# A change to a kernel

A Trainium2 kernel in Tile for eight cores. Each change is traced through the code before it is run; then its result is given, and at the end why.

## The inputs

From the reference program:

~~~python
kernel_name = 'mk_adaln_d1_jaxref_r8_0be8da'
~~~

The reference program's inputs, by name, type and shape, before any split over the cores:

~~~text
L0_attn_x: bfloat16 [8, 512, 128]
L0_attn_pre_norm_w: bfloat16 [128]
L0_attn_conv_w: bfloat16 [128, 1, 4]
L0_attn_conv_b: bfloat16 [128]
L0_attn_w_a: bfloat16 [128, 128]
L0_attn_w_i: bfloat16 [128, 128]
L0_attn_w_v: bfloat16 [128, 128]
L0_attn_out_proj_w: bfloat16 [128, 128]
L0_attn_decay_bias: bfloat16 [128]
L0_attn_ffn_norm_w: bfloat16 [128]
L0_attn_w_gate_up: bfloat16 [1024, 128]
L0_attn_w_down: bfloat16 [128, 512]
L0_ffn_gamma: bfloat16 [128]
L0_ffn_beta: bfloat16 [128]
L0_ffn_Wr: bfloat16 [128, 8]
L0_ffn_br: bfloat16 [8]
L0_ffn_W1: bfloat16 [8, 128, 512]
L0_ffn_b1: bfloat16 [8, 512]
L0_ffn_W2: bfloat16 [8, 512, 128]
L0_ffn_b2: bfloat16 [8, 128]
L0_c: bfloat16 [8, 128]
L0_wmod: bfloat16 [128, 768]
~~~

## The kernel

This version passes the check below. Parts that the changes do not touch are left out, as marked.

~~~python
from contextlib import ExitStack
from concourse import mybir
from concourse.masks import make_identity
from concourse.replica_groups import PhysicalAddress, get_dma_mask_from_physical, logical_to_physical_core_id
F32 = mybir.dt.float32
BF = mybir.dt.bfloat16
ALU = mybir.AluOpType
ACT = mybir.ActivationFunctionType
AX = mybir.AxisListType
ET = mybir.EngineType
ALL = ("core_a", "core_b", "hbm")
LNEXP = "natural_log_exp_and_others"
def input_shard_spec():
    return {"L0_attn_x": (ALL, None, None), "L0_c": (ALL, None)}
def kernel(tc, ins, outs):
    nc = tc.nc
    pe, act, dve, pool, sp = nc.tensor, nc.scalar, nc.vector, nc.gpsimd, nc.sync
    out = outs[0]
    g = lambda k: ins[k][(slice(None),) * len(ins[k].shape)]
    with ExitStack() as es:
        sb = es.enter_context(tc.sbuf_pool(name="sb", bufs=1))
        ps = es.enter_context(tc.psum_pool(name="ps", bufs=1))
        def S(shape, dt, name):
            return sb.tile(shape, dt, name=name)
        def bank(tag, bufs, shape=(128, 512), dt=F32):
            return ps.tile(list(shape), dt, name=tag, tag=tag, bufs=bufs)
        W = lambda: bank("w", 4)
# ... lines 28 to 54 stand in the diff
        load(wo[:], g("L0_attn_out_proj_w"))
        wgu = S([128, 2, 4, 128], BF, "wgu")
        load(wgu[:], g("L0_attn_w_gate_up").rearrange("(h p c) d -> p h c d", h=2, c=4))
        fnw = col("L0_attn_ffn_norm_w")
        wd = S([128, 128, 4], BF, "wd")
        load(wd[:], g("L0_attn_w_down").rearrange("d (p c) -> d p c", c=4))
        w1 = S([128, 8, 128, 4], BF, "w1")
        w2 = S([128, 8, 4, 128], BF, "w2")
        b1 = S([128, 8, 4], BF, "b1")
        def load_w2(lo, hi):
            load(w2[:, lo:hi], g("L0_ffn_W2")[lo:hi].rearrange("e (p c) h -> p e c h", c=4))
        def load_w1(lo, hi):
            load(w1[:, lo:hi], g("L0_ffn_W1")[lo:hi].rearrange("e d (p c) -> d e p c", c=4))
        load_w2(0, 2)
        load(b1[:], g("L0_ffn_b1").rearrange("e (p c) -> p e c", c=4))
        bet = col("L0_ffn_beta")
        load_w1(0, 4)
        load_w1(4, 8)
        load_w2(2, 4)
        load_w2(4, 8)
        gam = col("L0_ffn_gamma")
        wr = S([128, 8], BF, "wr")
        load(wr[:], g("L0_ffn_Wr"))
        b2 = S([8, 128], BF, "b2")
# ... lines 79 to 85 stand in the diff
        dve.memset(junk[:], 0.0)
        ident = S([128, 128], BF, "ident")
        make_identity(nc, ident[:])
        identf = S([128, 128], F32, "identf")
        pool.tensor_copy(identf[:], ident[:])
        eln = S([128, 1], F32, "eln")
        dve.memset(eln[:], 1e-5)
        erm = S([128, 1], F32, "erm")
        dve.memset(erm[:], 1e-6)
        hnT = S([128, 515], BF, "hnT")
        dve.memset(hnT[:, 0:3], 0.0)
        tmask = S([32, 4], F32, "tmask")
        ones1 = S([1, 128], BF, "ones1")
        dve.memset(ones1[:], 1.0)
        mhalf = S([128, 2], F32, "mhalf")
        pool.memset(mhalf[:], -0.5)
        onesc = S([128, 256], F32, "onesc")
# ... lines 103 to 108 stand in the diff
        for ev in every:
            pool.memset(ev[:, 1:8], 0.0)
        def warm(n, cols=256):
            t_ = bank("jk", 1)
            for _ in range(n):
                pe.matmul(t_[:, 0:cols], om[:], junk[:, 0:cols], start=True, stop=True)
        warm(12)
        xs = lambda h, j: x_sb[:, h, j, :]
        mv = S([128, 2, 2, 2], F32, "mv")
        st = S([128, 2, 2, 6], F32, "st")
        lnv = S([128, 2, 2], F32, "lnv")
        rs = S([128, 2, 2], F32, "rs")
        z = S([128, 2, 2, 128], F32, "z")
        ce_ = S([128, 1], F32, "ce_")
        sc_ = S([128, 1], BF, "sc_")
        mod = S([128, 6], F32, "mod")
        sa, ca, ga, sb_, cb, gb = [mod[:, i:i + 1] for i in range(6)]
        def stats(h):
            for j in range(2):
                dve.bn_stats(st[:, h, j, :], xs(h, j))
            for j in range(2):
                dve.bn_aggr(mv[:, h, j, :], st[:, h, j, :])
        def rstd(h):
            act.activation(lnv[:, h], mv[:, h, :, 1], ACT.Ln, bias=eln[:])
# ... lines 133 to 143 stand in the diff
            zps[h] = W()
# ... lines 145 to 169 stand in the diff
            for j in range(2):
                pe.transpose(xtp[:, 256 * h + 128 * j:256 * h + 128 * j + 128], xs(h, j), ident[:])
        mp = W()
        mpb = bank("xo", 2)
        def modcol(i, o):
            one = i in (1, 4)
# ... lines 176 to 231 stand in the diff
        pool.tensor_scalar(sgn[:], sgn[:], -1.0, None, op0=ALU.add)
# ... lines 233 to 260 stand in the diff
        cs16 = S([128, 1], BF, "cs16")
        csm = S([128, 1], BF, "csm")
        De = S([128, 1], F32, "De")
        csg = S([128, 1], F32, "csg")
        a = S([128, 512], F32, "a")
        ig = S([128, 512], F32, "ig")
        iv = S([128, 512], F32, "iv")
        a2 = S([128, 512], F32, "a2")
        def gate(h, j, q, c0=0):
            for k in range(4):
                pe.matmul(q[:, c0:c0 + 256], wk[:, k, j, :], hnT[:, k + 256 * h:k + 256 * h + 256], start=(k == 0), stop=(k == 3))
            return q
        qa0 = gate(0, 1, W())
        qa1 = gate(1, 1, W())
# ... lines 275 to 290 stand in the diff
        act.activation(HV(a, 0), qa0[:, 0:256], ACT.Sigmoid, bias=bias[:, 1:2])
# ... lines 292 to 304 stand in the diff
        w = S([128, 512], F32, "w_")
        s_ = S([128, 512], F32, "s_")
        rec = S([128, 512], BF, "rec")
        def decay(h):
            for n in range(4):
                if h == 0 and n % 2 == 0:
                    dve.tensor_scalar(HV(ac, n // 2), HV(a, n // 2), 1e-10, None, op0=ALU.max)
                c0 = 256 * h + 64 * n
                dve.tensor_tensor_scan(cd[:, c0:c0 + 64], ac[:, c0:c0 + 64], onesc[:, 0:64], 1e10, op0=ALU.mult, op1=ALU.mult)
        decay(0)
# ... lines 315 to 320 stand in the diff
        wdT = S([128, 4, 128], BF, "wdT")
        wdTc = S([128, 4, 128], BF, "wdTc")
        wgp = [ps.tile([128, 512], BF, name="w", tag="w", bufs=4), ps.tile([128, 512], BF, name="xo", tag="xo", bufs=2)]
        wdp = bank("tr", 1)
# ... lines 325 to 337 stand in the diff
            dve.scalar_tensor_tensor(HV(s_, h), HV(w, h), 1e-4, HV(cd, h), op0=ALU.max, op1=ALU.mult)
        dve.tensor_tensor_scan(HV(rec, 0), HV(ac, 0), HV(s_, 0), 0.0, op0=ALU.mult, op1=ALU.add)
        dve.tensor_tensor_scan(HV(rec, 1), HV(ac, 1), HV(s_, 1), rec[:, 255:256], op0=ALU.mult, op1=ALU.add)
        w2g = S([128, 8, 4, 128], BF, "w2g")
        def scale_w2(es):
            for e in es:
                pool.tensor_tensor(w2g[:, e], w2[:, e], gbb.unsqueeze(1).to_broadcast([128, 4, 128]), op=ALU.mult)
        scale_w2(range(1))
        pool.tensor_copy(betB[:], bet[:].to_broadcast([128, 128]))
        pool.tensor_scalar(rb1[:], b1[:], 0.0, None, op0=ALU.max)
        scale_w2(range(1, 6))
        pool.tensor_copy(gamf[:], gam[:])
        pool.tensor_tensor(csg[:], csb[:], gamf[:], op=ALU.mult)
        sq2 = S([128, 512], BF, "sq2")
        hn2T = S([128, 512], BF, "hn2T")
        x1s, m2, xos = [], [], []
        def xo_pre(h):
            xo = bank("xo", 2)
            xos.append(xo)
            pe.matmul(xo[:, 0:256], dgaC[:], HV(hb, h), start=True, stop=False)
            pe.matmul(xo[:, 0:256], Cm[:], HV(xT, h), start=False, stop=False)
            pe.matmul(xo[:, 0:256], woT[:, 1], HV(rec, h), start=False, stop=False)
        gq = [None, None]
        def g_pre(h):
            q = gq[h] = W() if h else bank("jk", 1)
            pe.matmul(q[:, 0:256], Ng[:], HV(hb, h), start=True, stop=False)
            pe.matmul(q[:, 0:256], N0[:], HV(xT, h), start=False, stop=False)
            pe.matmul(q[:, 0:256], woT[:, 3], HV(rec, h), start=False, stop=False)
        tk = lambda ap, h, j: tj(HV(ap, h))[:, j, :]
        bs = [None]
        def bs_mm(h, lhs, rhs, stop=False):
            for j in range(2):
                t = 2 * h + j
                pe.matmul(bs[0][:, t * 128:(t + 1) * 128], lhs(j), rhs(j), start=False, stop=stop)
        for h in range(2):
            x1s.append(W())
            m2.append(W())
            pe.matmul(x1s[h][:, 0:256], ident[:], HV(hb, h), start=True, stop=False)
        b1ps = bank("jk", 1)
        b1v = b1ps[:, 0:32].rearrange("p (a b) -> p a b", a=8)
        pe.matmul(b1v, ident[:], b1[:], start=True, stop=False)
        def b1mm(es):
# ... lines 380 to 395 stand in the diff
                e, c = ces.pop(0)
                pe.matmul(cp[:, e:e + 1], w2g[:, e, c, :], rb1[:, e, c:c + 1], start=(c == 0), stop=(c == 3))
        rt = S([128, 4], F32, "rt")
        x1c = S([128, 512], F32, "x1c")
        def rms2_stats(h):
# ... lines 401 to 407 stand in the diff
            for c in range(2):
                pe.matmul(m2[h][:, 256 + 128 * c:384 + 128 * c], rt[:, 2 * h + c:2 * h + c + 1].to_broadcast([128, 128]), identf[:], start=True, stop=True)
# ... lines 410 to 434 stand in the diff
        dve.tensor_scalar(dgc[:], ident[:], gc[:], None, op0=ALU.mult)
        av = S([128, 4, 512], BF, "av")
        sq3 = S([128, 512], BF, "sq3")
        sqg = S([128, 512], BF, "sqg")
        gB = S([128, 512], BF, "gB")
        hcb = S([128, 512], BF, "hcb")
        zb = S([128, 512], BF, "zb")
        zgg = S([128, 512], F32, "zgg")
        xnT = S([128, 512], BF, "xnT")
        cmp = S([128, 2, 6, 2], F32, "cmp")
        hc, stb = xos, [None, None]
        def xo_down(h, cs):
            for c in cs:
                pe.matmul(xos[h][:, 0:256], wdTc[:, c, :], HV(av[:, c], h), start=False, stop=(c == 3))
        def g_down(h, cs):
            for c in cs:
                pe.matmul(gq[h][:, 0:256], wdN[:, c, :], HV(av[:, c], h), start=False, stop=(c == 3))
        slp = S([128, 2, 256], F32, "slp")
        def glu(h, c):
            gp = W()
            pe.matmul(gp[:, 0:256], wguT[:, 0, c, :], HV(hn2T, h), start=True, stop=True)
            pe.matmul(gp[:, 256:512], wguT[:, 1, c, :], HV(hn2T, h), start=True, stop=True)
            if (h, c) == (0, 0):
                act.activation(slp[:, 0], gp[:, 0:256], ACT.Silu)
                return gp
            sl = sb.tile([128, 256], F32, name="sl", tag="sl", bufs=4)
            act.activation(sl[:], gp[:, 0:256], ACT.Silu)
            dve.tensor_tensor(HV(av[:, c], h), sl[:], gp[:, 256:512], op=ALU.mult)
        gp0 = glu(0, 0)
        glu(0, 1)
        act.copy(slp[:, 1], gp0[:, 256:512])
        pool.tensor_tensor(HV(av[:, 0], 0), slp[:, 0], slp[:, 1], op=ALU.mult)
        glu(0, 2)
# ... lines 468 to 473 stand in the diff
        glu(1, 3)
        scale_w2(range(6, 8))
        dve.tensor_scalar(De[:], cp[:, 16:17], 0.5, 1e-5, op0=ALU.mult, op1=ALU.add)
        def b2_sq(h):
            act.activation(HV(sq3, h), hc[h][:, 0:256], ACT.Square)
            dve.tensor_copy(HV(gB, h), gq[h][:, 0:256])
            act.activation(HV(sqg, h), gq[h][:, 0:256], ACT.Square)
        def b2_stats(h):
            stb[h] = W()
            for i, (src, v) in enumerate(((sq3, om[:, 0:1]), (gB, csm[:]), (sqg, om[:, 0:1]))):
                for c in range(2):
                    k = 256 * h + 128 * c
                    pe.matmul(stb[h][:, 2 * i + c:2 * i + c + 1], src[:, k:k + 128], v, start=True, stop=True)
        def b2_rows(h, dst, k):
            for c in range(2):
                pe.matmul(dst[:, 128 * c:128 * c + 128], cmp[:, h, k, c:c + 1].to_broadcast([128, 128]), identf[:], start=True, stop=True)
        def b2_scales(h):
            A, r3, pB, t, v, r4 = [cmp[:, h, i] for i in range(6)]
            s = stb[h]
            dve.tensor_scalar(A, s[:, 0:2], 1e-5, None, op0=ALU.add)
            pool.tensor_tensor(r3, A, mhalf[:], op=ALU.pow)
            dve.reciprocal(pB, A)
            dve.tensor_tensor(pB, pB, s[:, 4:6], op=ALU.mult)
            dve.tensor_tensor(t, r3, s[:, 2:4], op=ALU.mult)
            dve.scalar_tensor_tensor(v, t, De[:], pB, op0=ALU.add, op1=ALU.add)
            b2_rows(h, s[:, 256:512], 1)
            pool.tensor_tensor(r4, v, mhalf[:], op=ALU.pow)
            dve.scalar_tensor_tensor(HV(zgg, h), HV(gB, h), gamf[:], s[:, 256:512], op0=ALU.mult, op1=ALU.mult)
        def b2_xn(h):
            p4 = W()
            b2_rows(h, p4[:, 0:256], 5)
            dve.scalar_tensor_tensor(HV(xnT, h), HV(zgg, h), csg[:], p4[:, 0:256], op0=ALU.add, op1=ALU.mult)
        def b2_z(h):
            dve.tensor_tensor(HV(zb, h), HV(hcb, h), stb[h][:, 256:512], op=ALU.mult)
        def bs_av(h, c0, c1):
            for c in range(c0, c1):
                bs_mm(h, lambda j: tk(av[:, c], h, j), lambda j: wdT[:, c, :])
        xo_down(0, range(4))
        g_down(0, range(4))
        b2_sq(0)
        xo_down(1, range(3))
        g_down(1, range(3))
        b2_stats(0)
        b2_scales(0)
        xo_down(1, (3,))
        g_down(1, (3,))
        b2_sq(1)
        act.copy(HV(hcb, 0), hc[0][:, 0:256])
        bs[0] = bank("jk", 1)
        pe.matmul(bs[0][:].rearrange("p (a b) -> p a b", a=4), om[:], sgb.unsqueeze(1).to_broadcast([128, 4, 128]), start=True, stop=False)
        bs_mm(0, lambda j: ident[:], lambda j: xs(0, j))
        b2_stats(1)
        bs_mm(1, lambda j: ident[:], lambda j: xs(1, j))
        act.copy(HV(hcb, 1), hc[1][:, 0:256])
        act.preload_act_table_set("exp_and_others")
        bs_av(0, 0, 4)
        b2_xn(0)
        b2_scales(1)
        pe.matmul(cp[:, 48:56], betB[:], wr[:], start=True, stop=True)
        pe.matmul(cp[:, 8:16], b2[:], ident[0:8, 0:8], start=True, stop=True)
        cemm(32)
        brb = S([128, 8], F32, "brb")
        ce = S([128, 8], F32, "ce")
        cb2 = S([128, 8], F32, "cb2")
        tot = S([128, 1], F32, "tot")
        ddT = S([128, 4, 8], F32, "ddT")
        dve.tensor_tensor(brb[:], cp[:, 48:56], br[:], op=ALU.add)
        b2_z(0)
        acc = S([128, 4, 128], F32, "acc")
        dd = S([32, 128], BF, "dd")
        ddd = S([32, 4, 128], BF, "ddd")
        lg = S([128, 4, 8], F32, "lg")
        t8 = S([128, 4, 8], F32, "t8")
        G = S([128, 4, 8], F32, "G")
        mk = S([128, 4, 8], F32, "mk")
        sm = S([128, 4], F32, "sm")
        GT = S([32, 128], BF, "GT")
        bc = lambda ap: ap.to_broadcast([128, 4, 8])
        lp = cp[:, 64:96]
        def logits(h):
# ... lines 554 to 556 left out
        def router(k):
            if k == 0:
                dve.tensor_tensor(lg[:], lp.rearrange("p (a b) -> p a b", a=4), brb[:].unsqueeze(1).to_broadcast([128, 4, 8]), op=ALU.add)
                for t in range(4):
                    dve.max(t8[:, t], lg[:, t])
            elif k == 1:
                dve.tensor_tensor(mk[:], lg[:], bc(t8[:, :, 1:2]), op=ALU.is_ge)
                dve.tensor_tensor(lg[:], lg[:], bc(t8[:, :, 0:1]), op=ALU.subtract)
            elif k == 2:
                act.activation(G[:], lg[:], ACT.Exp)
            elif k == 3:
                dve.reduce_sum(sm[:], G[:], axis=AX.X)
                dve.reciprocal(sm[:], sm[:])
                dve.tensor_tensor(G[:], G[:], mk[:], op=ALU.mult)
                dve.tensor_tensor(G[:], G[:], bc(sm[:].unsqueeze(2)), op=ALU.mult)
# ... lines 572 to 574 left out
        def up_(e, hs, on_dve=(2,), cs=range(4)):
            lo, hi = cols(hs)
            h1 = h1s[e] if e in h1s else sb.tile([128, 4, 512], BF, name="h1", tag="h1", bufs=4)
            for c in cs:
                q = W()
                pe.matmul(q[:, 0:hi - lo], w1[:, e, :, c], xnT[:, lo:hi], start=True, stop=True)
                if c in on_dve:
                    dve.tensor_scalar(h1[:, c, lo:hi], q[:, 0:hi - lo], b1f[:, e, c:c + 1], 0.0, op0=ALU.add, op1=ALU.max)
                else:
                    act.activation(h1[:, c, lo:hi], q[:, 0:hi - lo], ACT.Relu, bias=b1f[:, e, c:c + 1])
            h1s[e] = h1
        ys = {}
        def dn(e, ts, tag=None):
            h1 = h1s[e]
            if tag:
                ys[e] = bank(tag, 2 if tag == "xo" else 1)
# ... lines 591 to 595 left out
        def gating(e, hs):
            y = ys[e]
            for h in hs:
                for j in range(2):
                    t = 2 * h + j
                    dve.scalar_tensor_tensor(osb(t) if e == 7 else acc[:, t], y[:, t * 128:(t + 1) * 128], G[:, t, e:e + 1],
                                             acc[:, t], op0=ALU.mult, op1=ALU.add)
        H0, H1, HB = (0,), (1,), (0, 1)
        def gtr():
            gtp = cp[0:32, 256:384]
            pe.transpose(gtp, G[:].rearrange("p t e -> p (t e)"), identf[:])
            act.copy(GT[:], gtp)
        A, B = (0, 1), (2, 3)
        dve.tensor_copy(ce[:], cp[:, 0:8])
        dve.scalar_tensor_tensor(cb2[:], cp[:, 8:16], gb, ce[:], op0=ALU.mult, op1=ALU.add)
# ... lines 611 to 613 left out
        for h in range(2):
            bs_mm(h, lambda j: tk(hb, h, j), lambda j: dga[:])
            bs_mm(h, lambda j: tk(rec, h, j), lambda j: woT[:, 2])
# ... lines 617 to 620 left out
        for _ in range(6):
            pe.matmul(cp[:, 384:512], om[:], junk[:, 0:128], start=True, stop=True)
        logits(0)
        dve.reduce_sum(tot[:], cb2[:], axis=AX.X)
        dve.tensor_scalar(ddT[:], ce[:].unsqueeze(1).to_broadcast([128, 4, 8]), -1.0, tot[:], op0=ALU.mult, op1=ALU.add)
# ... lines 626 to 631 left out
        dn(0, (0,), "xo")
# ... lines 633 to 636 left out
        pe.transpose(cp[0:32, 128:256], ddT[:].rearrange("p t e -> p (t e)"), identf[:])
        dn(0, (2,))
        router(2)
        act.copy(dd[:], cp[0:32, 128:256])
        pool.tensor_tensor(ddd[:], dd[:].unsqueeze(1).to_broadcast([32, 4, 128]), tmask[:].unsqueeze(2).to_broadcast([32, 4, 128]), op=ALU.mult)
# ... lines 642 to 645 left out
        dn(1, (0,), "xo")
# ... lines 647 to 652 left out
        act.copy(acc[:].rearrange("p a b -> p (a b)"), bs[0][:])
# ... lines 654 to 657 left out
        tag = iter(("jk", "xo", "xo", "tr", "jk", "xo", "xo", "tr", "jk"))
# ... lines 659 to 697 left out
        for (a, b), ev in zip(pieces, every):
            for r0, r1 in ((0, 1), (1, 8)):
                sp.dma_start(out=out[r0:r1].rearrange("b (h p j) d -> p b h (j d)", h=2, j=2)[:, :, a // 2], in_=ev[:, r0:r1, :])
~~~

## The check

Each version is built for the chip and then run in the instruction-level simulator with its race detector on. The run must end, and the outputs must be finite and agree with the reference within bounds. A version can fail by a data race, a semaphore race, a deadlock, NaN or inf, wrong values, a read of memory that it has not written, or a refusal by the build. The simulator fills memory that was never written with NaN and refuses most reads of bytes that still belong to an earlier tile. Tile gives a tile its slot at its first write; tiles of one tag take their slots in the order in which the code first writes them, while other ready work may be reordered; a deadlock over slots is found when the kernel is built. The race detector takes semaphore waits and drains, with what follows from them, as order. Queue order serves between TensorE's matmuls and transposes, except in the row-tile case below; on another engine it does not order a compute instruction's write after an earlier compute instruction's read, whatever the distance. It also counts as data races, when nothing orders them, two engines on one PSUM bank and 32-partition quadrant, reads included; two matmuls from different row tiles of one tiling mode into one bank and quadrant; and two Pool instructions in which different Q7 cores both read or both write the same 16 partitions, the cores being counted from each operand's start partition. A wait on an engine's compute instruction covers its earlier compute instructions. Most reads of SBUF or PSUM bytes last written under another tensor's name are refused, padding included.

## Change 1, to the kernel above

~~~diff
--- before.py
+++ after.py
@@ -28,27 +28,28 @@
         TR = lambda: bank("tr", 1, (128, 512), BF)
         HV = lambda t_, h: t_[:, 256 * h:256 * h + 256]
         es.enter_context(tc.manual_schedule(engines={ET.PE, ET.Activation, ET.DVE, ET.Pool, ET.SP}))
-        def load(t_, src):
-            sp.dma_start(out=t_, in_=src)
-        def col(k):
+        def load(t_, src, q=sp):
+            q.dma_start(out=t_, in_=src)
+        def col(k, q=sp):
             t_ = S([128, 1], BF, "c_" + k)
             src = g(k)
-            load(t_[:], src.rearrange("a d -> d a") if len(src.shape) == 2 else src.rearrange("(d a) -> d a", a=1))
+            load(t_[:], src.rearrange("a d -> d a") if len(src.shape) == 2 else src.rearrange("(d a) -> d a", a=1), q)
             return t_
         x_sb = S([128, 2, 2, 128], BF, "x_sb")
         xv = g("L0_attn_x")[0].rearrange("(h p j) d -> p h j d", p=128, j=2)
         load(x_sb[:, 0], xv[:, 0])
         load(x_sb[:, 1], xv[:, 1])
-        cT = col("L0_c")
         wmod = S([128, 768], BF, "wmod")
-        load(wmod[:, 0:256], g("L0_wmod")[:, 0:256])
+        cw = S([128, 4], BF, "cw")
+        act.preload_act_table_set(LNEXP)
+        cT = col("L0_c", act)
+        load(wmod[:, 0:256], g("L0_wmod")[:, 0:256], act)
+        load(cw[:], g("L0_attn_conv_w").rearrange("d a k -> d (a k)"), act)
+        pnw = col("L0_attn_pre_norm_w", act)
         wq = S([128, 3, 128], BF, "wq")
         for i, k in enumerate(["L0_attn_w_v", "L0_attn_w_a", "L0_attn_w_i"]):
             load(wq[:, i, :], g(k))
         load(wmod[:, 256:768], g("L0_wmod")[:, 256:768])
-        cw = S([128, 4], BF, "cw")
-        load(cw[:], g("L0_attn_conv_w").rearrange("d a k -> d (a k)"))
-        pnw = col("L0_attn_pre_norm_w")
         cvb = col("L0_attn_conv_b")
         dcb = col("L0_attn_decay_bias")
         wo = S([128, 128], BF, "wo")
@@ -79,7 +80,6 @@
         load(b2[:], g("L0_ffn_b2"))
         br = S([128, 8], BF, "br")
         load(br[:], g("L0_ffn_br").rearrange("(a e) -> a e", a=1).to_broadcast([128, 8]))
-        act.preload_act_table_set(LNEXP)
         om = S([128, 128], BF, "om")
         dve.memset(om[:], 1.0 / 128)
         junk = S([128, 512], BF, "junk")
@@ -103,6 +103,8 @@
         pool.memset(onesc[:], 1.0)
         dve.reduce_sum(tmask[:], identf[0:32, 0:32].rearrange("p (t e) -> p t e", t=4), axis=AX.X)
         rb1 = S([128, 8, 4], BF, "rb1")
+        Cm = S([128, 128], BF, "Cm")
+        pool.tensor_tensor(Cm[:], ident[:], om[:], op=ALU.subtract)
         pieces = [(0, 2), (2, 4)]
         every = [S([128, 8, 128 * (b - a)], BF, f"every{a}") for a, b in pieces]
         osb = lambda t: next(ev[:, 0, 128 * (t - a):128 * (t - a) + 128] for ev, (a, b) in zip(every, pieces) if a <= t < b)
@@ -133,11 +135,10 @@
             act.activation(rs[:, h], lnv[:, h], ACT.Exp, scale=-0.5)
         hT = S([128, 512], F32, "hT")
         hb = S([128, 512], BF, "hb")
-        sq = S([128, 512], BF, "sq")
-        lnr = S([128, 512], F32, "lnr")
-        R = S([128, 512], F32, "R")
+        sq = S([128, 2, 2, 128], BF, "sq")
+        rr = S([128, 2, 2], F32, "rr")
         tj = lambda ap: ap.rearrange("d (p j) -> d j p", j=2)
-        zps = [None, None]
+        zps, m1 = [None, None], [None, None]
         def znorm(h, j):
             dve.tensor_scalar(z[:, h, j], xs(h, j), mv[:, h, j, 0:1], rs[:, h, j:j + 1], op0=ALU.subtract, op1=ALU.mult)
         def ztr(h):
@@ -145,25 +146,34 @@
             for j in range(2):
                 pe.transpose(zps[h][:, j * 128:(j + 1) * 128], z[:, h, j], identf[:])
         def hmod(h):
+            act.activation(sq[:, h].rearrange("d j p -> d (j p)"), zps[h][:, 0:256], ACT.Square, scale=ca, bias=sa)
             dve.tensor_scalar(tj(HV(hT, h)), zps[h][:, 0:256].rearrange("d (j p) -> d j p", j=2), ca, sa, op0=ALU.mult, op1=ALU.add)
-        def rms(h, src, dst, eps, lnt, Rt):
-            mp_ = W()
-            pe.matmul(mp_[:, 0:256], om[:], HV(dst, h), start=True, stop=True)
-            act.activation(HV(lnt, h), mp_[:, 0:256], ACT.Ln, bias=eps[:])
-            act.activation(HV(Rt, h), HV(lnt, h), ACT.Exp, scale=-0.5)
-        stats(0)
-        stats(1)
-        act.activation(lnv[:, 0], mv[:, 0, :, 1], ACT.Ln, bias=eln[:])
+        def rms1_stats(h):
+            m1[h] = W()
+            for j in range(2):
+                pe.matmul(m1[h][:, j:j + 1], sq[:, h, j], om[:, 0:1], start=True, stop=True)
+            act.activation(rr[:, h], m1[h][:, 0:2], ACT.Ln, bias=erm[:])
+        def rms1_rows(h):
+            for j in range(2):
+                pe.matmul(tj(HV(m1[h], 1))[:, j], rr[:, h, j:j + 1].to_broadcast([128, 128]), identf[:], start=True, stop=True)
+            dve.tensor_tensor(hnT[:, 3 + 256 * h:259 + 256 * h], HV(hT, h), HV(m1[h], 1), op=ALU.mult)
+        for j in range(2):
+            dve.bn_stats(st[:, 0, j, :], xs(0, j))
+        for j in range(2):
+            dve.bn_aggr(mv[:, 0, j, :], st[:, 0, j, :])
         act.activation(ce_[:], cT[:], ACT.Exp, scale=-1.0)
-        act.activation(rs[:, 0], lnv[:, 0], ACT.Exp, scale=-0.5)
+        rstd(0)
+        dve.bn_stats(st[:, 1, 0, :], xs(1, 0))
+        dve.bn_stats(st[:, 1, 1, :], xs(1, 1))
+        dve.tensor_scalar(ce_[:], ce_[:], 1.0, None, op0=ALU.add)
+        dve.bn_aggr(mv[:, 1, 0, :], st[:, 1, 0, :])
+        dve.reciprocal(ce_[:], ce_[:])
+        dve.bn_aggr(mv[:, 1, 1, :], st[:, 1, 1, :])
         rstd(1)
-        dve.tensor_scalar(ce_[:], ce_[:], 1.0, None, op0=ALU.add)
-        znorm(0, 0)
-        dve.reciprocal(ce_[:], ce_[:])
-        znorm(0, 1)
         dve.tensor_tensor(sc_[:], ce_[:], cT[:], op=ALU.mult)
-        znorm(1, 0)
-        znorm(1, 1)
+        for h in range(2):
+            for j in range(2):
+                znorm(h, j)
         xT = S([128, 512], BF, "xT")
         xtp = ps.tile([128, 512], BF, name="xo", tag="xo", bufs=2)
         for h in range(2):
@@ -176,56 +186,46 @@
             pe.matmul(o, wmod[:, 128 * i:128 * i + 128], sc_[:], start=True, stop=not one)
             if one:
                 pe.matmul(o, ones1[:], ones1[:, 0:1], start=False, stop=True)
-        ztr(0)
         for i in range(2):
             modcol(i, mp[:, i:i + 1])
-        dve.tensor_copy(mod[:, 0:2], mp[:, 0:2])
+        act.copy(mod[:, 0:2], mp[:, 0:2])
+        ztr(0)
         wqp = TR()
         for j in range(3):
             pe.transpose(wqp[:, j * 128:(j + 1) * 128], wq[:, j, :], ident[:])
         ztr(1)
-        hmod(0)
-        hmod(1)
-        for i in range(2, 6):
-            modcol(i, mpb[:, i:i + 1])
-        warm(5)
         wqT = S([128, 3, 128], BF, "wqT")
-        act.copy(xT[:].rearrange("d (h p j) -> d h j p", h=2, j=2), xtp[:].rearrange("d (h j p) -> d h j p", h=2, j=2))
         act.copy(wqT[:].rearrange("p a b -> p (a b)"), wqp[:, 0:384])
-        act.activation(HV(sq, 0), HV(hT, 0), ACT.Square)
-        act.activation(HV(sq, 1), HV(hT, 1), ACT.Square)
-        mp_ = [W(), W()]
-        for h in range(2):
-            pe.matmul(mp_[h][:, 0:256], om[:], HV(sq, h), start=True, stop=True)
-            warm(2)
-        act.activation(HV(lnr, 0), mp_[0][:, 0:256], ACT.Ln, bias=erm[:])
-        act.activation(HV(lnr, 1), mp_[1][:, 0:256], ACT.Ln, bias=erm[:])
-        act.activation(HV(R, 0), HV(lnr, 0), ACT.Exp, scale=-0.5)
-        act.activation(HV(R, 1), HV(lnr, 1), ACT.Exp, scale=-0.5)
-        act.preload_act_table_set("sigmoid_and_others")
         scw = S([128, 4], F32, "scw")
         dve.tensor_tensor(scw[:], cw[:], pnw[:].to_broadcast([128, 4]), op=ALU.mult)
         wk = S([128, 4, 3, 128], BF, "wk")
-        def taps(k):
-            dve.tensor_scalar(wk[:, k].rearrange("p a b -> p (a b)"), wqT[:].rearrange("p a b -> p (a b)"), scw[:, k:k + 1], None, op0=ALU.mult)
+        def taps(j):
+            for k in range(4):
+                dve.tensor_scalar(wk[:, k, j, :], wqT[:, j, :], scw[:, k:k + 1], None, op0=ALU.mult)
+        hmod(0)
+        hmod(1)
+        rms1_stats(0)
+        rms1_stats(1)
+        act.activation(rr[:], rr[:], ACT.Exp, scale=-0.5)
+        act.preload_act_table_set("sigmoid_and_others")
+        for i in range(2, 6):
+            modcol(i, mpb[:, i:i + 1])
         dve.tensor_copy(mod[:, 2:6], mpb[:, 2:6])
-        for k in range(4):
-            taps(k)
-        woT = S([128, 4, 128], BF, "woT")
-        wot0 = bank("tr", 1)
-        pe.matmul(wot0[:, 0:128], wo[:], ident[:], start=True, stop=True)
-        dve.tensor_copy(woT[:, 0], wot0[:, 0:128])
+        taps(1)
         bias = S([128, 3], F32, "bias")
         bp = W()
         for j in range(3):
             pe.matmul(bp[:, j:j + 1], wqT[:, j, :], cvb[:], start=True, stop=True)
-        warm(3)
-        for h in range(2):
-            dve.tensor_tensor(hnT[:, 3 + 256 * h:259 + 256 * h], HV(hT, h), HV(R, h), op=ALU.mult)
-        Cm = S([128, 128], BF, "Cm")
-        pool.tensor_tensor(Cm[:], ident[:], om[:], op=ALU.subtract)
-        for h in range(2):
-            pool.tensor_copy(HV(hb, h), HV(hT, h))
+        dve.tensor_copy(bias[:], bp[:, 0:3])
+        dve.tensor_tensor(bias[:, 1:2], bias[:, 1:2], dcb[:], op=ALU.add)
+        warm(2)
+        rms1_rows(0)
+        warm(2)
+        rms1_rows(1)
+        taps(2)
+        taps(0)
+        act.copy(xT[:].rearrange("d (h p j) -> d h j p", h=2, j=2), xtp[:].rearrange("d (h j p) -> d h j p", h=2, j=2))
+        woT = S([128, 4, 128], BF, "woT")
         sgn = S([128, 2], F32, "sgn")
         m2 = mod[:, 2:6:3]
         pool.tensor_scalar(sgn[:], m2, 0.0, 2.0, op0=ALU.is_ge, op1=ALU.mult)
@@ -233,28 +233,23 @@
         pool.tensor_tensor(m2, m2, sgn[:], op=ALU.mult)
         pool.tensor_scalar(m2, m2, 0.25, None, op0=ALU.max)
         pool.tensor_tensor(m2, m2, sgn[:], op=ALU.mult)
-        gbc = S([128, 2, 128], BF, "gbc")
-        gs = S([128, 2], F32, "gs")
+        gs = S([128, 2], BF, "gs")
         pool.tensor_copy(gs[:, 0:1], gb)
         pool.tensor_tensor(gs[:, 1:2], gb, sb_, op=ALU.mult)
+        sbc = S([128, 1], BF, "sbc")
+        pool.tensor_copy(sbc[:], sb_)
+        Mcb = S([128, 128], BF, "Mcb")
+        pool.tensor_scalar(Mcb[:], Cm[:], cb, None, op0=ALU.mult)
+        dga = S([128, 128], BF, "dga")
+        dgaC = S([128, 128], BF, "dgaC")
+        pool.tensor_scalar(dgaC[:], Cm[:], ga, None, op0=ALU.mult)
+        pool.tensor_scalar(dga[:], ident[:], ga, None, op0=ALU.mult)
         gc = S([128, 1], F32, "gc")
         pool.tensor_tensor(gc[:], gb, cb, op=ALU.mult)
-        sbc = S([128, 1], BF, "sbc")
-        pool.tensor_copy(sbc[:], sb_)
         fnwf = S([128, 1], F32, "fnwf")
-        pool.tensor_copy(fnwf[:], fnw[:])
         gamf = S([128, 1], F32, "gamf")
         betB = S([128, 128], BF, "betB")
         b1f = S([128, 8, 4], F32, "b1f")
-        dga = S([128, 128], BF, "dga")
-        dgaC = S([128, 128], BF, "dgaC")
-        dve.tensor_copy(bias[:], bp[:, 0:3])
-        dve.tensor_tensor(bias[:, 1:2], bias[:, 1:2], dcb[:], op=ALU.add)
-        dve.tensor_scalar(dga[:], ident[:], ga, None, op0=ALU.mult)
-        dve.tensor_scalar(dgaC[:], Cm[:], ga, None, op0=ALU.mult)
-        dve.tensor_copy(gbc[:], gs[:].unsqueeze(2).to_broadcast([128, 2, 128]))
-        Mcb = S([128, 128], BF, "Mcb")
-        dve.tensor_scalar(Mcb[:], Cm[:], cb, None, op0=ALU.mult)
         N0 = S([128, 128], BF, "N0")
         Ng = S([128, 128], BF, "Ng")
         wdN = S([128, 4, 128], BF, "wdN")
@@ -275,16 +270,17 @@
         qi0 = gate(0, 2, W())
         qi1 = gate(1, 2, W())
         gp = bank("xo", 2)
-        pe.matmul(gp[:, 0:128], gbc[:, 0], ident[:], start=True, stop=True)
-        pe.matmul(gp[:, 128:256], gbc[:, 1], ident[:], start=True, stop=True)
+        for i in range(2):
+            pe.matmul(gp[:, 128 * i:128 * i + 128], gs[:, i:i + 1].to_broadcast([128, 128]), ident[:], start=True, stop=True)
         pe.matmul(gp[:, 256:257], Cm[:], sbc[:], start=True, stop=True)
+        pe.matmul(gp[:, 384:512], Cm[:], Mcb[:], start=True, stop=True)
+        qv = bank("tr", 1)
+        for h in range(2):
+            gate(h, 0, qv, 256 * h)
         wop = bank("xo", 2)
-        pe.matmul(wop[:, 384:512], Cm[:], Mcb[:], start=True, stop=True)
-        qv = bank("tr", 1)
-        for h in range(2):
-            gate(h, 0, qv, 256 * h)
-        pe.matmul(wop[:, 0:128], wo[:], dgaC[:], start=True, stop=True)
-        pe.matmul(wop[:, 128:256], wo[:], dga[:], start=True, stop=True)
+        pe.matmul(wop[:, 0:128], wo[:], ident[:], start=True, stop=True)
+        pe.matmul(wop[:, 128:256], wo[:], dgaC[:], start=True, stop=True)
+        pe.matmul(wop[:, 256:384], wo[:], dga[:], start=True, stop=True)
         gpa = S([128, 257], BF, "gpa")
         gbb, sgb = gpa[:, 0:128], gpa[:, 128:256]
         csb = S([128, 1], F32, "csb")
@@ -292,13 +288,8 @@
         act.activation(HV(a, 1), qa1[:, 0:256], ACT.Sigmoid, bias=bias[:, 1:2])
         act.activation(HV(ig, 0), qi0[:, 0:256], ACT.Sigmoid, bias=bias[:, 2:3])
         act.activation(HV(ig, 1), qi1[:, 0:256], ACT.Sigmoid, bias=bias[:, 2:3])
+        act.copy(N0[:], gp[:, 384:512])
         act.copy(gpa[:], gp[:, 0:257])
-        act.copy(csb[:], gp[:, 256:257])
-        act.copy(cs16[:], gp[:, 256:257])
-        act.activation(csm[:], gp[:, 256:257], ACT.Copy, scale=2.0 / 128)
-        act.copy(N0[:], wop[:, 384:512])
-        act.activation(Ng[:], wop[:, 384:512], ACT.Copy, scale=ga)
-        pe.matmul(wop[:, 256:384], wo[:], Ng[:], start=True, stop=True)
         act.preload_act_table_set("sqrt_and_others")
         ac = S([128, 512], F32, "ac")
         cd = S([128, 512], F32, "cd")
@@ -315,6 +306,10 @@
         decay(1)
         for h in range(2):
             pool.tensor_tensor(HV(a2, h), HV(a, h), HV(a, h), op=ALU.mult)
+        pool.tensor_scalar(Ng[:], N0[:], ga, None, op0=ALU.mult)
+        for h in range(2):
+            pool.tensor_copy(HV(hb, h), HV(hT, h))
+        pool.tensor_copy(fnwf[:], fnw[:])
         for h in range(2):
             dve.scalar_tensor_tensor(HV(iv, h), HV(qv, h), bias[:, 0:1], HV(ig, h), op0=ALU.add, op1=ALU.mult)
         wguT = S([128, 2, 4, 128], BF, "wguT")
@@ -325,13 +320,24 @@
         for hf in range(2):
             for c in range(4):
                 pe.transpose(wgp[hf][:, c * 128:(c + 1) * 128], wgu[:, hf, c, :], ident[:])
+        pe.matmul(wop[:, 384:512], wo[:], Ng[:], start=True, stop=True)
         warm(4)
         for c in range(4):
             pe.matmul(wdp[:, c * 128:(c + 1) * 128], wd[:, :, c], dgaC[:], start=True, stop=True)
         for h in range(2):
             act.activation(HV(w, h), HV(a2, h), ACT.Sqrt, scale=-1.0, bias=1.0)
-        act.copy(woT[:, 1:4].rearrange("p a b -> p (a b)"), wop[:, 0:384])
-        act.copy(wdTc[:].rearrange("p a b -> p (a b)"), wdp[:])
+        act.copy(woT[:].rearrange("p a b -> p (a b)"), wop[:])
+        def wgu_ev(h):
+            act.activation(wguT[:, h].rearrange("p a b -> p (a b)"), wgp[h][:], ACT.Copy, scale=fnwf[:])
+        wgu_ev(0)
+        wdp3 = bank("xo", 2)
+        for c in range(4):
+            pe.matmul(wdp3[:, c * 128:(c + 1) * 128], wd[:, :, c], Ng[:], start=True, stop=True)
+        wgu_ev(1)
+        act.copy(csb[:], gp[:, 256:257])
+        act.copy(cs16[:], gp[:, 256:257])
+        act.activation(csm[:], gp[:, 256:257], ACT.Copy, scale=2.0 / 128)
+        act.copy(wdN[:].rearrange("p a b -> p (a b)"), wdp3[:])
         for h in range(2):
             dve.scalar_tensor_tensor(HV(cd, h), HV(cd, h), 1.0, HV(iv, h), op0=ALU.min, op1=ALU.mult)
         for h in range(2):
@@ -380,16 +386,8 @@
             for e in es:
                 for c in range(4):
                     pe.matmul(b1v[:, e, c:c + 1], w1[:, e, :, c], bet[:], start=False, stop=False)
-        b1mm(range(5))
-        wdp2 = bank("tr", 1)
-        for c in range(4):
-            pe.matmul(wdp2[:, c * 128:(c + 1) * 128], wd[:, :, c], dga[:], start=True, stop=True)
-        b1mm(range(5, 6))
-        act.copy(wdT[:].rearrange("p a b -> p (a b)"), wdp2[:])
+        b1mm(range(4))
         pe.matmul(x1s[0][:, 0:256], woT[:, 0], HV(rec, 0), start=False, stop=True)
-        wdp3 = bank("tr", 1)
-        for c in range(4):
-            pe.matmul(wdp3[:, c * 128:(c + 1) * 128], wd[:, :, c], Ng[:], start=True, stop=True)
         ces = [(e, c) for e in range(8) for c in range(4)]
         def cemm(n):
             for _ in range(n):
@@ -401,7 +399,6 @@
             for c in range(2):
                 k = 256 * h + 128 * c
                 pe.matmul(m2[h][:, c:c + 1], sq2[:, k:k + 128], om[:, 0:1], start=True, stop=True)
-            act.copy(HV(x1c, h), x1s[h][:, 0:256])
             act.activation(rt[:, 2 * h:2 * h + 2], m2[h][:, 0:2], ACT.Sqrt, bias=erm[:])
         def rms2_rows(h):
             dve.reciprocal(rt[:, 2 * h:2 * h + 2], rt[:, 2 * h:2 * h + 2])
@@ -410,25 +407,26 @@
         def rms2_apply(h):
             dve.tensor_tensor(HV(hn2T, h), HV(x1c, h), m2[h][:, 256:512], op=ALU.mult)
         act.activation(HV(sq2, 0), x1s[0][:, 0:256], ACT.Square)
-        b1mm(range(6, 8))
-        pe.matmul(b1ps[:, 0:32], ones1[:], junk[0:1, 0:32], start=False, stop=True)
+        act.copy(HV(x1c, 0), x1s[0][:, 0:256])
         rms2_stats(0)
-        act.copy(b1f[:], b1v)
         pe.matmul(x1s[1][:, 0:256], woT[:, 0], HV(rec, 1), start=False, stop=True)
         act.activation(HV(sq2, 1), x1s[1][:, 0:256], ACT.Square)
+        dve.tensor_copy(wdTc[:].rearrange("p a b -> p (a b)"), wdp[:])
         xo_pre(0)
-        g_pre(0)
+        rms2_rows(0)
         rms2_stats(1)
+        act.copy(HV(x1c, 1), x1s[1][:, 0:256])
         act.preload_act_table_set("silu_and_others")
-        def wgu_ev(h):
-            dve.tensor_scalar(wguT[:, h].rearrange("p a b -> p (a b)"), wgp[h][:], fnwf[:], None, op0=ALU.mult)
-        wgu_ev(0)
-        rms2_rows(0)
-        wgu_ev(1)
         rms2_rows(1)
         rms2_apply(0)
+        b1mm(range(4, 8))
+        pe.matmul(b1ps[:, 0:32], ones1[:], junk[0:1, 0:32], start=False, stop=True)
+        act.copy(b1f[:], b1v)
+        wdp2 = bank("tr", 1)
+        for c in range(4):
+            pe.matmul(wdp2[:, c * 128:(c + 1) * 128], wd[:, :, c], dga[:], start=True, stop=True)
         rms2_apply(1)
-        dve.tensor_copy(wdN[:].rearrange("p a b -> p (a b)"), wdp3[:])
+        dve.tensor_copy(wdT[:].rearrange("p a b -> p (a b)"), wdp2[:])
         cp = bank("tr", 1)
         pe.matmul(cp[:, 16:17], csm[:].to_broadcast([128, 128]), cs16[:], start=True, stop=True)
         dgc = S([128, 128], BF, "dgc")
@@ -468,6 +466,7 @@
         glu(0, 3)
         glu(1, 0)
         xo_pre(1)
+        g_pre(0)
         glu(1, 1)
         g_pre(1)
         glu(1, 2)
~~~

### Trace

1. The hunks, in order.
- Loads: `load` and `col` take a queue `q`. `cT`, `wmod[:, 0:256]`, `cw` and `pnw` move to the ACT queue, after an earlier `act.preload_act_table_set(LNEXP)`.
- The later preload is removed.
- `Cm` moves up, on Pool.
- `sq` becomes a `[128, 2, 2, 128]` BF tile, `rr` replaces `lnr` and `R`, and `m1` joins `zps`.
- The first RMS norm: `rms1_stats` and `rms1_rows` use two `w` banks, `m1[0]` and `m1[1]`; the statistics are reordered.
- `mod[:, 0:2]` is evacuated by ACT. `taps` now goes by j. `wot0` (tag `tr`) is gone.
- Gain columns: `gbc` is gone, `gs` becomes BF, and `dga`, `dgaC` and `Mcb` move to Pool.
- The `gp` bank (tag `xo`) gains columns 384:512; `wop` (tag `xo`) gets three products, and a fourth later.
- The ACT reads of `gp` for `csb`, `cs16` and `csm` move from before the sqrt preload to after `wgu_ev(1)`. `Ng` moves to Pool.
- `hb` and `fnwf` move to later on Pool.
- The `wop[:, 384:512]` matmul moves behind the `wgp` transposes. `wgu_ev` moves to ACT, and `wdp3` becomes an `xo` tile.
- `b1mm` is split 4 + 4, `wdp2` moves, the `x1c` copies move, and `g_pre(0)` moves behind `xo_pre(1)`.

2. Loads. `act` as an issuing queue is legal: the Trainium skill says a DMA issued from ACT is HWDGE. No cast is involved, since the tiles keep the BF dtype they had. Each moved load writes the same named tile as before, ahead of its readers `ce_`, `modcol` and `scw`. This closes.

3. RMS statistics. `sq[:, h].rearrange("d j p -> d (j p)")` takes 256 columns from `zps[h][:, 0:256]`, with the scale and bias columns `ca` and `sa` in F32, written by `act.copy(mod[:, 0:2], mp[:, 0:2])`. In `rms1_stats`, lhsT `sq[:, h, j]` is `[128, 128]` and rhs is `om[:, 0:1]`, so token p of chunk j gets its mean square in column j of `m1[h]`. `act.activation(rr[:, h], ..., ACT.Ln)` and then `Exp` with scale −0.5 give the inverse root. In `rms1_rows` the broadcast of `rr[:, h, j:j+1]` against `identf` puts value p into column p on every partition, and `tj(HV(m1[h], 1))[:, j]` places it at 2p + j. `hT` has the same order. F32 meets F32 there. The values close.

4. `w` slots, four of them. First writes on PE: `mp` 1, `zps[0]` 2, `zps[1]` 3, `m1[0]` 4, `m1[1]` 5, `bp` 6, `qa0` 7, `qa1` 8, `qi0` 9, `qi1` 10, `wgp[0]` 11. Number 5 can take the slot of `mp`, freed by the ACT copy of `mod`. Number 6 can take that of `zps[0]`, freed after `hmod(0)`. Number 7 takes `zps[1]`; number 8 takes `bp`, read by `dve.tensor_copy(bias[:], bp[:, 0:3])`; 9 takes `m1[0]`, whose last reader is the `hnT` multiply on DVE; 10 takes `m1[1]`; 11 takes `qa0`, read by the first Sigmoid. None of those readers depends on a later PE instruction. The `w` tag closes here.

5. `tr`, one slot: `wqp`, then `qv`, `wdp`, `wdp2`, `cp`. `qv` is freed by the `iv` operations on DVE. `wdp` is freed by `dve.tensor_copy(wdTc...)`, which needs only the `wdp` matmuls, and `wdp2` comes later on PE. `cp` waits for the `wdT` copy. No loop by itself.

6. `jk`, one slot: `b1ps` is opened by `pe.matmul(b1v, ident[:], b1[:], start=True, stop=False)`, fed by `b1mm(range(4))` and `b1mm(range(4, 8))`, and read by `act.copy(b1f[:], b1v)`. Does another `jk` tile come between? `g_pre(0)`, which takes `jk`, now stands after `xo_pre(1)`, behind that copy. This closes.

7. `xo`, two slots. First writes on PE: `xtp` 1, `mpb` 2, `gp` 3, `wop` 4, `wgp[1]` 5, `wdp3` 6. `gp` and `wop` take the slots freed by the `xT` copy on ACT and the `mod[:, 2:6]` copy on DVE. When `wgp[1]` is first written both slots hold `gp` and `wop`, so one of those must have ended. Which accesses remain for each?

8. `gp`: its last readers are now `act.copy(csb[:], gp[:, 256:257])`, `act.copy(cs16[:], gp[:, 256:257])` and `act.activation(csm[:], gp[:, 256:257], ACT.Copy, scale=2.0 / 128)`. They stand on ACT after `wgu_ev(1)`, which reads `wgp[1][:]`. So `gp` ends only after `wgp[1]` has been written and read, if ACT keeps code order.

9. `wop`: its last write is `pe.matmul(wop[:, 384:512], wo[:], Ng[:], start=True, stop=True)`, which PE issues after all eight `pe.transpose(wgp[hf]...)`. Its last read is `act.copy(woT[:]..., wop[:])`, which needs that matmul. So `wop` ends only after PE has passed the transposes into `wgp[1]`.

10. Could either order be turned round? The `es.enter_context(tc.manual_schedule(engines={ET.PE, ET.Activation, ET.DVE, ET.Pool, ET.SP}))` line names PE and ACT among the engines whose schedule is given by the code. Under that order, at c = 0 of hf = 1, PE needs an `xo` slot. `wop` would be freed by ACT only after a PE instruction four transposes further on. `gp` would be freed by ACT only after `wgu_ev(1)`, which waits on that same transpose. Both paths return to the blocked instruction. If the builder were free to move the `Ng` matmul ahead of the transposes the cycle would open, but the named engines speak against that.

11. Was the cycle there before the change? The removed lines read `csb`, `cs16` and `csm` from `gp` directly after the `gpa` copy, before the sqrt preload, so `gp` ended before `wgp[1]` was needed. The old matmul `pe.matmul(wop[:, 256:384], wo[:], Ng[:], ...)` also stood before the transposes. Both exits are closed by the change, and the suspicion stands.

12. Remaining places. `N0` is written by ACT from `gp[:, 384:512]`, and `Ng` by Pool from SBUF only, so Pool never touches PSUM. `gs` in BF is broadcast against a BF `ident`. `fnwf` is written on Pool before `wgu_ev` reads it as a scale. `hb` is written before `pe.matmul(x1s[h]...)`. Single-shot groups with `start=True` share the banks of `gp` and `wop` safely, since none accumulates across another. Growth in SBUF is negative, as `lnr` and `R` are gone. These close.

13. The forecast rests on the `xo` tag: two slots held by `gp` and `wop`, with `wgp[1]` needed before either can be released. In the given engine order it occurs on every run, and a deadlock over slots is found when the kernel is built, before any value is computed. No other fault was found that would come earlier. The expected result is a deadlock at build time.

Verdict before the run: it deadlocks (chance of passing: 5 in 100).

### Result

The version deadlocked.

~~~text
concourse.bass_interp.DeadlockException: Deadlock detected!
Tile xo_415 (needed by I-421, InstMatmult from kernel.py::322) is waiting for a slot of tag 'xo' (without tag= or offset=, a tile's tag is its name) of pool 'ps' (bufs=2); all of that tag's slots are held by xo_361, xo_375.
If the tiles on a line above must be live at the same time, raise bufs= for their tag or give some of them another tag.
Core 0, ins I-422, InstMatmult from kernel.py::322 deadlocked waiting for instruction I-421, InstMatmult from kernel.py::322 to start in instruction I-422
Core 0, ins I-423, InstMatmult from kernel.py::322 deadlocked waiting for instruction I-421, InstMatmult from kernel.py::322 to start in instruction I-423
Core 0, ins I-425, InstMatmult from kernel.py::323 deadlocked waiting for instruction I-424, InstMatmult from kernel.py::322 to start in instruction I-425
Core 0, ins I-427, InstMatmult from kernel.py::116 deadlocked waiting for instruction I-425, InstMatmult from kernel.py::323 to start in instruction I-427
Core 0, ins I-428, InstMatmult from kernel.py::116 deadlocked waiting for instruction I-427, InstMatmult from kernel.py::116 to start in instruction I-428
Core 0, ins I-429, InstMatmult from kernel.py::116 deadlocked waiting for instruction I-428, InstMatmult from kernels/tile_own_7
~~~

## Trying a fix

Steps 7 to 10 found it: `xo_415`, needed by I-421, is likely `wgp[1]`, and the two holders `xo_361` and `xo_375` are likely `gp` and `wop`. The message is cut. One holder must end early; returning three ACT reads beside `gpa` frees `gp` and keeps the deferred `Ng` product.

~~~diff
--- before.py
+++ after.py
@@ -291,4 +291,7 @@
         act.copy(N0[:], gp[:, 384:512])
         act.copy(gpa[:], gp[:, 0:257])
+        act.copy(csb[:], gp[:, 256:257])
+        act.copy(cs16[:], gp[:, 256:257])
+        act.activation(csm[:], gp[:, 256:257], ACT.Copy, scale=2.0 / 128)
         act.preload_act_table_set("sqrt_and_others")
         ac = S([128, 512], F32, "ac")
@@ -335,7 +338,4 @@
             pe.matmul(wdp3[:, c * 128:(c + 1) * 128], wd[:, :, c], Ng[:], start=True, stop=True)
         wgu_ev(1)
-        act.copy(csb[:], gp[:, 256:257])
-        act.copy(cs16[:], gp[:, 256:257])
-        act.activation(csm[:], gp[:, 256:257], ACT.Copy, scale=2.0 / 128)
         act.copy(wdN[:].rearrange("p a b -> p (a b)"), wdp3[:])
         for h in range(2):
~~~

The three reads need only finished `gp` matmuls, so `gp` ends without `wgp[1]`, which takes its slot. `wdp3` then takes that of `wop` after the `woT` copy, `xos[0]` that of `wgp[1]`, and `xos[1]` that of `wdp3`. No tile is added. The risk is a second fault that the build error hid, in the new norm, the moved loads or the left-out lines; recounts of `w`, `tr` and `jk` found none, so a pass is expected. Chance of passing: 86 in 100.

The patched version passed the check.

The message settles the tile names. By the line numbers of the first diff, line 322 is the `wgp` transpose and line 323 the `wop[:, 384:512]` matmul, so I-421 to I-424 are the four transposes of hf = 1, `xo_415` is `wgp[1]`, and the holders are the two `xo` tiles before it, `gp` and `wop`. The run confirms that freeing `gp` early removes the cycle, and the second fault named as a risk did not show; the patched version was not run on a chip. The patch cures the fault and adds no order beyond code order. It gives up one part of the change, the late place of the three reads on ACT. Moving the `Ng` matmul ahead of the `wgp` transposes is another place to mend, untested here.

## Why change 1 failed

The rule that decides the case: a tile gets its slot at its first write, and a slot is free only after its holder's last access. Under `tc.manual_schedule` PE and ACT keep code order, so a last access that stands on its engine behind the waiting first write, or behind an instruction that itself waits for that write, never comes. Before the change both holders could end: the three reads of `gp` stood beside the `gpa` copy, ahead of the sqrt preload, and every matmul into `wop` stood ahead of the transposes.

On a chip. The build stops while the instructions are being ordered, so no program exists and nothing reaches a chip.

The trace in hindsight. The forecast was right and its cause is the real one; steps 7 to 10 decided it.

Besides the `wgu_ev(1)` of step 8, the `woT` copy stands ahead of the `gp` reads on ACT, and it alone already closes the loop.

Step 10's doubt about moving that matmul is settled: the build did not move it. The patched version passed with the matmul left where the change put it, so one early release was enough.

To carry over. When reads or writes of a tile are moved later on a manually ordered engine, list, for each tile of that tag, the last access of every slot holder and check that at least one, with everything it waits for, can finish before the next tile's first write.
